# A change to a kernel

A Trainium2 kernel in raw Bass. Each change is traced through the code before it is run; then its result is given, and at the end why.

## The inputs

From the reference program:

~~~python
kernel_name = 'mk_adj_resnorm_d1_adj_r2_4123bd'
_drawn_inputs = setup_inputs
def setup_inputs(seed: int=0):
    np.random.seed(seed)
    _w = jnp.asarray
    def _rec_inputs():
        import jax
        import jax.numpy as jnp
        _gk = jax.random.key(seed)
        x = 7.22e-05 + 1 * jax.random.normal(jax.random.fold_in(_gk, 1), (64, 128, 128), jnp.float32)
        _w = (1.0 + jnp.arange(128, dtype=jnp.float32)) ** (-0.5)
        _w = _w / _w.mean()
        _pij = jnp.clip(0.015625 * _w[:, None] * _w[None, :], 0.0, 1.0)
        _a = jax.random.uniform(jax.random.fold_in(_gk, 2), (64, 128, 128)) < _pij
        _af = _a.astype(jnp.float32)
        adj = _af
        _nm = jnp.ones((64, 128), dtype=bool)
        nodemask = jnp.where(_nm, 1.0, 0.0).astype(jnp.float32)
        return (x, adj, nodemask)
    x, adj, nodemask = _rec_inputs()
    def _L0_gnn_setup():
        import jax, jax.numpy as jnp
        import numpy as np
        B, N, D, C, L = (64, 256, 128, 128, 5)
        EDGE_P = 0.02
        def _gru_cell(m, h, w_ih, w_hh, b_ih, b_hh):
            gi = m @ w_ih.T + b_ih
            gh = h @ w_hh.T + b_hh
            i_r, i_z, i_n = jnp.split(gi, 3, axis=-1)
            h_r, h_z, h_n = jnp.split(gh, 3, axis=-1)
            r = jax.nn.sigmoid(i_r + h_r)
            z = jax.nn.sigmoid(i_z + h_z)
            n = jnp.tanh(i_n + r * h_n)
            return (1.0 - z) * n + z * h
        key = jax.random.key(seed)
        ks = jax.random.split(key, 8)
        x = jax.random.normal(ks[0], (B, N, D), dtype=jnp.float32)
        adj = (jax.random.uniform(ks[1], (B, N, N)) < EDGE_P).astype(jnp.float32)
        mask = jnp.ones((B, N), dtype=jnp.float32)
        s = 1.0 / np.sqrt(C).astype(np.float32)
        weight = jax.random.uniform(ks[2], (L, C, C), minval=-s, maxval=s, dtype=jnp.float32)
        w_ih = jax.random.uniform(ks[3], (3 * C, C), minval=-s, maxval=s, dtype=jnp.float32)
        w_hh = jax.random.uniform(ks[4], (3 * C, C), minval=-s, maxval=s, dtype=jnp.float32)
        b_ih = jax.random.uniform(ks[5], (3 * C,), minval=-s, maxval=s, dtype=jnp.float32)
        b_hh = jax.random.uniform(ks[6], (3 * C,), minval=-s, maxval=s, dtype=jnp.float32)
        return dict(x=x, adj=adj, mask=mask, weight=weight, w_ih=w_ih, w_hh=w_hh, b_ih=b_ih, b_hh=b_hh)
    _L0_gnn_all = _L0_gnn_setup()
    _L0_gnn_in = {k: v for k, v in _L0_gnn_all.items() if k in ('weight', 'w_ih', 'w_hh', 'b_ih', 'b_hh')}
    del _L0_gnn_all
    return {'x': x, 'adj': adj, 'nodemask': nodemask, 'L0_gnn_weight': _L0_gnn_in['weight'], 'L0_gnn_w_ih': _L0_gnn_in['w_ih'], 'L0_gnn_w_hh': _L0_gnn_in['w_hh'], 'L0_gnn_b_ih': _L0_gnn_in['b_ih'], 'L0_gnn_b_hh': _L0_gnn_in['b_hh']}
def setup_inputs(seed=0):
    import zlib
    import numpy as np
    out = dict(_drawn_inputs(seed))
    spreads = {}
    factors = {}
    for name, (base, spread) in spreads.items():
        noise = np.random.default_rng([zlib.crc32(name.encode()), seed]).standard_normal(out[name].shape)
        drawn = base * np.exp(spread * noise) if base else spread * noise
        out[name] = jnp.asarray(drawn.astype(out[name].dtype))
    for name, factor in factors.items():
        out[name] = (out[name] * factor).astype(out[name].dtype)
    return out
~~~

## The kernel

This version passes the check below. Parts that the changes do not touch are left out, as marked.

~~~python
import concourse.bass as bass
from concourse import mybir
from contextlib import ExitStack
def gated_graph_layers(
    nc: bass.Bass,
    x: bass.AP,
    xT: bass.AP,
    adj: bass.AP,
    weightT: bass.AP,
    w_T: bass.AP,
    columns: bass.AP,
    out: bass.AP,
):
    fp32 = mybir.dt.float32
    fp16 = mybir.dt.float16
    i32 = mybir.dt.int32
    ALU = mybir.AluOpType
    ACT = mybir.ActivationFunctionType
    AX = mybir.AxisListType
    RMAX = bass.bass_isa.ReduceOp.max
    ds = bass.ds
    GRAPHS, N, C = x.shape
    LAYERS = weightT.shape[0]
    GATES = 3
    PER_TILE = 4
    W = PER_TILE * N
    TILES = 4
    GROUPS = GRAPHS // (PER_TILE * TILES)
    STEPS = LAYERS * TILES
    LAST = LAYERS - 1
    PAD = TILES
    LN_EPS = 1e-5
    GR, GZ, GN = 0, 1, 2
    EXP_ONE = float(1 << 23)
    TOP = 14
    PEAK = TILES + 5
    PEAK_ALL = PEAK + 1
    SCALES_IN = PEAK + 3
    START = PEAK + 4
    NORM = TILES + 5
    STORE = NORM + 2
    RELOAD = 3
    NORM_DVE, NORM_ACT, NORM_POOL = (0, 1), (2,), (3,)
    LEAD = 2 * TILES
    def after(base, step):
        return base + (step + 1 + LEAD)
    def after_tile(group, t):
        return group * TILES + (t + 1 + LEAD)
    def tile_slots(first):
        return range(first, first + 2 * TILES, 2)
    def layer(step):
        return (step % STEPS) // TILES
    ctx = ExitStack()
    with ctx:
        def sb(name, shape, dt=fp32):
            return ctx.enter_context(nc.sbuf_tensor(name, shape, dt))
        def ps(name):
            return ctx.enter_context(nc.psum_tensor(name, [128, W], fp32))
        def sem(name):
            return ctx.enter_context(nc.semaphore(name))
# ... lines 61 to 63 left out
        BIH, BHH, MASKS = 0, GATES, 2 * GATES
        columns_sb = sb("columns_sb", [128, MASKS + GRAPHS + TILES * PER_TILE])
        bias_rz = sb("bias_rz", [128, 2])
        whh_hi = sb("whh_hi", [128, GATES * C], fp16)
        whh_lo = sb("whh_lo", [128, GATES * C], fp16)
        u_hi = [sb(f"u_hi{l}", [128, GATES * C], fp16) for l in range(LAYERS)]
        u_lo = [sb(f"u_lo{l}", [128, GATES * C], fp16) for l in range(LAYERS)]
        ident = sb("ident", [128, 128])
        w_peak = sb("w_peak", [128, 3])
        w_peaks = sb("w_peaks", [128, 3])
        w_bound = sb("w_bound", [128, 1])
        w_exp = sb("w_exp", [128, 1], i32)
        omega = sb("omega", [128, 1])
        omega_u = sb("omega_u", [128, 1])
        w_cols = sb("w_cols", [128, 2])
        nodes = sb("nodes", [128, (PAD + GROUPS * TILES) * W])
        xT_sb = [sb(f"xT_sb{t}", [128, W + 1]) for t in range(TILES)]
        adj_sb = [sb(f"adj_sb{t}", [128, W]) for t in range(TILES)]
        A = [sb(f"A{t}", [128, W], fp16) for t in range(TILES)]
        NEG, SIG, BHN, INV, OUT, MSK = 0, 1, 2, 3, 4, 5
        next_scale = sb("next_scale", [128, TILES, MSK + PER_TILE])
        scale = [sb(f"scale{t}", [128, MSK + PER_TILE]) for t in range(TILES)]
        peak = sb("peak", [128, TILES])
        peaks = sb("peaks", [128, TILES])
# ... lines 88 to 101 left out
        COLS = TILES * PER_TILE
# ... lines 103 to 112 left out
        P_hn, P_r, P_in, P_z = ps("P_hn"), ps("P_r"), ps("P_in"), ps("P_z")
        P_agg = [ps("P_agg0"), ps("P_agg1")]
        P_T = [ps("P_T0"), ps("P_T1")]
        fold_bank = [P_hn, P_in, P_z, P_T[0], P_T[1]]
        s_w, s_weight, s_columns = sem("s_w"), sem("s_weight"), sem("s_columns")
        s_load = [sem(f"s_load{t}") for t in range(TILES)]
        s_adj = [sem(f"s_adj{t}") for t in range(TILES)]
        s_nodes = [sem(f"s_nodes{t}") for t in range(TILES)]
        s_stored = [sem(f"s_stored{t}") for t in range(TILES)]
        s_node = [sem(f"s_node{t}") for t in range(TILES)]
        s_fill, s_ident, s_zeroed, s_bias = sem("s_fill"), sem("s_ident"), sem("s_zeroed"), sem("s_bias")
        s_fold, s_wpeak, s_wpeaks, s_wchain, s_omega = sem("s_fold"), sem("s_wpeak"), sem("s_wpeaks"), sem("s_wchain"), sem("s_omega")
        s_whi, s_wlo, s_wcols = sem("s_whi"), sem("s_wlo"), sem("s_wcols")
        s_hn, s_r, s_in, s_z, s_agg = sem("s_hn"), sem("s_r"), sem("s_in"), sem("s_z"), sem("s_agg")
        s_rsig, s_zsig, s_ntanh, s_ghi = sem("s_rsig"), sem("s_zsig"), sem("s_ntanh"), sem("s_ghi")
        s_t, s_u, s_v, s_h, s_glo, s_hhi = sem("s_t"), sem("s_u"), sem("s_v"), sem("s_h"), sem("s_glo"), sem("s_hhi")
        s_e, s_hlo = sem("s_e"), sem("s_hlo")
        s_A, s_peak, s_peaks, s_schain, s_scale, s_start, s_live = (
            sem("s_A"), sem("s_peak"), sem("s_peaks"), sem("s_schain"), sem("s_scale"), sem("s_start"), sem("s_live"))
        s_T, s_unscaled, s_total, s_stats, s_norm = sem("s_T"), sem("s_unscaled"), sem("s_total"), sem("s_stats"), sem("s_norm")
        s_finished, s_norm_dve, s_norm_act = sem("s_finished"), sem("s_norm_dve"), sem("s_norm_act")
        s_chain, s_rstd = sem("s_chain"), sem("s_rstd")
        SCALES = 2
        def node_cols(tile):
            return ds((tile + PAD) * W, W)
        def gate(ap, g):
            return ap[:, g * C:(g + 1) * C]
        def graph(ap, b):
            return ap[:, b * N:(b + 1) * N]
        def hi(ap):
            return ap[:, 0:W]
        def lo(ap):
            return ap[:, W:2 * W]
        def column(ap, c):
            return ap[:, c:c + 1]
        def products(engine, group, t):
            tile = group * TILES + t
            engine.tensor_tensor(next_scale[:, t, BHN:OUT + 1:2], next_scale[:, t, SIG:INV + 1:2], w_cols[:, :], ALU.mult)
            engine.tensor_scalar(next_scale[:, t, MSK:MSK + PER_TILE], columns_sb[:, ds(tile * PER_TILE + MASKS, PER_TILE)],
                                 next_scale[:, t, INV:INV + 1], None, ALU.mult).then_inc(s_scale, 1)
        block = ctx.enter_context(nc.Block())
        @block.sync
        def _(sp):
            def load_state(group, t):
                g0 = group * (TILES * PER_TILE) + t * PER_TILE
                sp.dma_start(xT_sb[t][:, 0:W].rearrange("c (b n) -> c b n", b=PER_TILE),
                             xT[ds(g0, PER_TILE), :, :].rearrange("b c n -> c b n")).then_inc(s_load[t], 16)
            def load_adjacency(group, t):
                g0 = group * (TILES * PER_TILE) + t * PER_TILE
                sp.dma_start(adj_sb[t][:, :].rearrange("i (b j) -> i b j", b=PER_TILE),
                             adj[ds(g0, PER_TILE), :, :].rearrange("b i j -> i b j")).then_inc(s_adj[t], 16)
            def load_nodes(group, t):
                g0 = group * (TILES * PER_TILE) + t * PER_TILE
                sp.dma_start(nodes[:, node_cols(group * TILES + t)].rearrange("n (b c) -> n b c", b=PER_TILE),
                             x[ds(g0, PER_TILE), :, :].rearrange("b n c -> n b c")).then_inc(s_nodes[t], 16)
            def reload_tile(group, t):
                sp.wait_ge(s_h, after(group * STEPS, t))
                load_state(group + 1, t)
                load_adjacency(group + 1, t)
                load_nodes(group + 1, t)
            def store_tile(group, t, last=False):
                sp.wait_ge(s_norm, after_tile(group, t))
                if last:
                    sp.wait_ge(s_norm_dve, t + 1)
                    sp.wait_ge(s_norm_act, t + 1)
                g0 = group * (TILES * PER_TILE) + t * PER_TILE
                sp.dma_start(out[ds(g0, PER_TILE), :, :].rearrange("b n c -> n b c"),
                             total[t][:, :].rearrange("n (b c) -> n b c", b=PER_TILE)).then_inc(s_stored[t], 16)
            def to_nodes(base, step):
                t = step % TILES
                sp.wait_ge(s_hlo, after(base, step))
                sp.nop(nofuse=True)
                sp.dma_start_transpose(h_nodes[t][:, :].rearrange("n (b c) -> n b c", b=2 * PER_TILE),
                                       h_parts[t][:, :]).then_inc(s_node[t], 16)
            def group_slots(g, first=False, last=False):
                for k in range(STEPS):
                    to_nodes(g * STEPS, k + TILES - 2)
                    if RELOAD <= k < RELOAD + TILES and not last:
                        reload_tile(g, k - RELOAD)
                    if STORE <= k < STORE + TILES and not first:
                        store_tile(g - 1, k - STORE)
# ... lines 194 to 226 left out
        def _(pe):
            def three_pass(bank, w_hi, w_lo, m_hi, m_lo, first, last):
                nc.tensor.matmul(bank[:, :], w_hi, m_hi, start=first, stop=False)
                nc.tensor.matmul(bank[:, :], w_hi, m_lo, start=False, stop=False)
                return nc.tensor.matmul(bank[:, :], w_lo, m_hi, start=False, stop=last)
            def aggregate(base, group, step):
                t = step % TILES
                pe.wait_ge(s_node[t], (group * LAYERS + (layer(step) + 1)) * 16)
                if layer(step) == 0:
                    pe.wait_ge(s_A, after_tile(group, t))
                pe.wait_ge(s_glo, after(base, step - 2))
                for b in range(PER_TILE):
                    nc.tensor.matmul(graph(P_agg[step % 2], b), graph(hi(h_nodes[t]), b), graph(A[t], b),
                                     start=True, stop=False)
                    mm = nc.tensor.matmul(graph(P_agg[step % 2], b), graph(lo(h_nodes[t]), b), graph(A[t], b),
                                          start=False, stop=True)
                mm.then_inc(s_agg, 1)
            def transpose(base, group, step):
                t = step % TILES
                pe.wait_ge(s_h, after(base, step))
                pe.wait_ge(s_unscaled, after_tile(group, t - 2))
                for b in range(PER_TILE):
                    mm = nc.tensor.transpose(graph(P_T[t % 2], b), graph(hT[t], b), ident[:, :])
                mm.then_inc(s_T, 1)
            def slot(base, group, k):
                t, i, l = k % TILES, k % 2, layer(k)
                h = hi(h_parts[t]), lo(h_parts[t])
                g = g_hi[i][:, :], g_lo[i][:, :]
                pe.wait_ge(s_hlo, after(base, k))
                pe.wait_ge(s_t, after(base, k - 1))
                three_pass(P_hn, gate(whh_hi, GN), gate(whh_lo, GN), *h, True, True).then_inc(s_hn, 1)
                pe.wait_ge(s_rsig, after(base, k - 1))
                three_pass(P_r, gate(whh_hi, GR), gate(whh_lo, GR), *h, True, False)
                pe.wait_ge(s_glo, after(base, k))
                three_pass(P_r, gate(u_hi[l], GR), gate(u_lo[l], GR), *g, False, True).then_inc(s_r, 1)
                pe.wait_ge(s_u, after(base, k - 1))
                three_pass(P_in, gate(u_hi[l], GN), gate(u_lo[l], GN), *g, True, True).then_inc(s_in, 1)
                if layer(k - 2) == LAST:
                    transpose(base, group + (k - 2) // STEPS, k - 2)
                pe.wait_ge(s_zsig, after(base, k - 1))
                three_pass(P_z, gate(whh_hi, GZ), gate(whh_lo, GZ), *h, True, False)
                aggregate(base, group + (k + 1) // STEPS, k + 1)
                three_pass(P_z, gate(u_hi[l], GZ), gate(u_lo[l], GZ), *g, False, True).then_inc(s_z, 1)
            for s in (s_hn, s_r, s_in, s_z, s_agg):
                pe.sem_inc(s, LEAD)
            pe.sem_inc(s_T, LEAD - 2)
            pe.wait_ge(s_w, 16)
            pe.wait_ge(s_weight, 16)
            pe.wait_ge(s_fill, 1)
            for l in range(LAYERS):
                nc.tensor.matmul(fold_bank[l][:, 0:GATES * C], wT_sb[:, l, :], wih_sb,
                                 start=True, stop=True).then_inc(s_fold, 1)
            aggregate(0, 0, 0)
            pe.wait_ge(s_wlo, 2)
            pe.wait_ge(s_ident, 1)
            with pe.Fori(0, GROUPS) as g:
                for k in range(STEPS):
                    slot(g * STEPS, g, k)
            end = GROUPS * STEPS
            transpose(end, GROUPS - 1, -2)
            transpose(end, GROUPS - 1, -1)
        @block.scalar
        def _(act):
            def z_gate(base, step):
                act.wait_ge(s_e, after(base, step - 2))
                act.wait_ge(s_v, after(base, step - 2))
                act.wait_ge(s_z, after(base, step))
                nc.scalar.activation(z_sb[step % 2][:, :], P_z[:, :], ACT.Sigmoid, bias=column(bias_rz, 1),
                                     scale=column(scale[step % TILES], OUT)).then_inc(s_zsig, 1)
            def r_gate(base, group, step):
                if layer(step) == 0:
                    act.wait_ge(s_live, after_tile(group, step % TILES))
                act.wait_ge(s_r, after(base, step))
                act.wait_ge(s_t, after(base, step - 2))
                nc.scalar.activation(r_sb[step % 2][:, :], P_r[:, :], ACT.Sigmoid, bias=column(bias_rz, 0),
                                     scale=column(scale[step % TILES], OUT)).then_inc(s_rsig, 1)
            def n_gate(base, step):
                act.wait_ge(s_u, after(base, step))
                act.wait_ge(s_v, after(base, step - 2))
                nc.scalar.activation(n_sb[step % 2][:, :], u_sb[step % 2][:, :], ACT.Tanh, bias=column(columns_sb, BIH + GN),
                                     scale=column(scale[step % TILES], OUT)).then_inc(s_ntanh, 1)
            def aggregate_high(base, step):
                act.wait_ge(s_agg, after(base, step))
                act.wait_ge(s_z, after(base, step - 2))
                nc.scalar.copy(g_hi[step % 2][:, :], P_agg[step % 2][:, :]).then_inc(s_ghi, 1)
            def scaled_start(group, t):
                act.wait_ge(s_load[t], group * 16 + 16)
                act.wait_ge(s_scale, after_tile(group, t))
                nc.scalar.activation(xT_sb[t][:, 0:W], xT_sb[t][:, 0:W], ACT.Copy,
                                     scale=next_scale[:, t, SIG:SIG + 1]).then_inc(s_start, 1)
            def first_start(t):
                act.wait_ge(s_schain, (t + 1 if t < 2 else TILES) * SCALES)
                nc.scalar.activation(xT_sb[t][:, 0:W], xT_sb[t][:, 0:W], ACT.Copy,
                                     scale=next_scale[:, t, SIG:SIG + 1]).then_inc(s_start, 1)
            def unscale(group, t):
                act.wait_ge(s_stored[t], group * 16 + 32)
                act.wait_ge(s_T, after_tile(group, t))
                for b in range(PER_TILE):
                    ins = nc.scalar.activation(graph(total[t], b), graph(P_T[t % 2], b), ACT.Copy,
                                               scale=column(scale[t], MSK + b))
                ins.then_inc(s_unscaled, 1)
            for s in (s_rsig, s_ntanh, s_ghi, s_start):
                act.sem_inc(s, LEAD)
# ... lines 330 to 368 left out
        def _(dve):
            def minus_change(base, step):
                i = step % 2
                dve.wait_ge(s_ntanh, after(base, step))
                dve.wait_ge(s_zsig, after(base, step))
                nc.vector.scalar_tensor_tensor(out=v_sb[i][:, :], in0=z_sb[i][:, :], scalar=-1.0, in1=n_sb[i][:, :],
                                               op0=ALU.add, op1=ALU.mult).then_inc(s_v, 1)
            def state_high(base, group, step):
                t = step % TILES
                if layer(step) == 0:
                    dve.wait_ge(s_start, after_tile(group, t))
                    src = xT_sb[t]
                else:
                    dve.wait_ge(s_h, after(base, step - TILES))
                    src = hT[t]
                dve.wait_ge(s_z, after(base, step - TILES))
                dve.wait_ge(s_agg, after(base, step - TILES))
                nc.vector.tensor_copy(hi(h_parts[t]), src[:, 0:W]).then_inc(s_hhi, 1)
            def new_state(base, group, step):
                t, i = step % TILES, step % 2
                dve.wait_ge(s_v, after(base, step))
                dve.wait_ge(s_e, after(base, step))
                dve.wait_ge(s_hlo, after(base, step))
                if layer(step) == 0:
                    dve.wait_ge(s_T, after_tile(group + step // STEPS - 1, t))
                nc.vector.scalar_tensor_tensor(out=hT[t][:, :], in0=v_sb[i][:, :], scalar=column(scale[t], NEG),
                                               in1=e_sb[i][:, :], op0=ALU.mult, op1=ALU.add).then_inc(s_h, 1)
            def reset_hidden(base, group, step):
                i = step % 2
                if layer(step) == 0:
                    dve.wait_ge(s_live, after_tile(group, step % TILES))
                dve.wait_ge(s_hn, after(base, step))
                dve.wait_ge(s_rsig, after(base, step))
                nc.vector.scalar_tensor_tensor(out=t_sb[i][:, :], in0=P_hn[:, :], scalar=column(scale[step % TILES], BHN),
                                               in1=r_sb[i][:, :], op0=ALU.add, op1=ALU.mult).then_inc(s_t, 1)
            def candidate(base, step):
                i = step % 2
                dve.wait_ge(s_in, after(base, step))
                dve.wait_ge(s_t, after(base, step))
                dve.wait_ge(s_ntanh, after(base, step - 2))
                nc.vector.tensor_tensor(u_sb[i][:, :], P_in[:, :], t_sb[i][:, :], ALU.add).then_inc(s_u, 1)
            def aggregate_low(base, step):
                i = step % 2
                dve.wait_ge(s_ghi, after(base, step))
                nc.vector.tensor_tensor(g_lo[i][:, :], P_agg[i][:, :], g_hi[i][:, :], ALU.subtract).then_inc(s_glo, 1)
            def adjacency(base, group, t, step):
                dve.wait_ge(s_adj[t], group * 16 + 16)
                dve.wait_ge(s_agg, after(base, step - TILES))
                nc.vector.tensor_scalar(A[t][:, :], adj_sb[t][:, :], 0.0, 1.0 / N, ALU.not_equal, ALU.mult).then_inc(s_A, 1)
            def largest(group, t):
                dve.wait_ge(s_load[t], group * 16 + 16)
                dve.wait_ge(s_peaks, after_tile(group - 1, t))
                nc.vector.tensor_reduce(column(peak, t), xT_sb[t][:, :], AX.X, ALU.max,
                                        apply_absolute_value=True).then_inc(s_peak, 1)
            def sigmas(group, t, count=1):
                tile, cols = group * TILES + t, slice(t, t + count)
                def chained(ins, done):
                    ins.then_inc(s_schain, count)
                    dve.wait_ge(s_schain, tile * SCALES + count * done)
                dve.wait_ge(s_peaks, after_tile(group, t + count - 1))
                dve.wait_ge(s_live, after_tile(group - 1, t + count - 1))
                chained(nc.vector.tensor_scalar(exps[:, cols], peaks[:, cols].bitcast(i32), 1.0 / EXP_ONE, None,
                                                ALU.mult), 1)
                nc.vector.tensor_scalar(next_scale[:, cols, SIG].bitcast(i32), exps[:, cols], -EXP_ONE,
                                        (254 + TOP) * EXP_ONE, ALU.mult, ALU.add)
                nc.vector.tensor_scalar(next_scale[:, cols, NEG].bitcast(i32), exps[:, cols], -EXP_ONE,
                                        (254 + TOP - 256) * EXP_ONE, ALU.mult, ALU.add)
                chained(nc.vector.tensor_scalar(next_scale[:, cols, INV].bitcast(i32), exps[:, cols], EXP_ONE,
                                                -TOP * EXP_ONE, ALU.mult, ALU.add), SCALES)
            def finish(t):
                dve.wait_ge(s_stored[t], 16 * GROUPS + 16)
                dve.wait_ge(s_nodes[t], 16 * GROUPS + 16)
                dve.wait_ge(s_T, after_tile(GROUPS - 1, t))
                x0 = ((GROUPS - 1) * TILES + t + PAD) * W
                for b in range(PER_TILE):
                    ins = nc.vector.scalar_tensor_tensor(out=graph(total[t], b), in0=graph(P_T[t % 2], b),
                                                         scalar=column(scale[t], MSK + b),
                                                         in1=nodes[:, x0 + b * N:x0 + (b + 1) * N],
                                                         op0=ALU.mult, op1=ALU.add)
                ins.then_inc(s_finished, 1)
                dve.wait_ge(s_finished, 1)
            def row_stats(group, t, finished=False):
                if not finished:
                    dve.wait_ge(s_total, after_tile(group, t))
                dve.wait_ge(s_rstd, group + 1)
                for b in range(PER_TILE):
                    ins = nc.vector.bn_stats(stats[:, t * PER_TILE + b, :], graph(total[t], b))
                ins.then_inc(s_stats, 1)
            MOMENTS, GUESS, NEWTON = 3, 1, 3
            CHAIN = MOMENTS + GUESS + 3 * NEWTON
            def chained(ins, count, done):
                ins.then_inc(s_chain, 1)
                dve.wait_ge(s_chain, count * CHAIN + done)
            def moments(count):
                dve.wait_ge(s_stats, after_tile(count, -1))
                even, odd = stats[:, :, 1], stats[:, :, 4]
                nc.vector.tensor_tensor(square_sum[:, :], stats[:, :, 2], stats[:, :, 5], ALU.add)
                nc.vector.tensor_tensor(mean_sum[:, :], even, odd, ALU.add)
                chained(nc.vector.tensor_tensor(mean_gap[:, :], even, odd, ALU.subtract), count, 1)
                nc.vector.tensor_scalar(var_eps[:, :], square_sum[:, :], 1.0 / C, LN_EPS, ALU.mult, ALU.add)
                chained(nc.vector.tensor_tensor(gap_square[:, :], mean_gap[:, :], mean_gap[:, :], ALU.mult), count, 2)
                chained(nc.vector.scalar_tensor_tensor(out=var_eps[:, :], in0=gap_square[:, :], scalar=0.25,
                                                       in1=var_eps[:, :], op0=ALU.mult, op1=ALU.add), count, MOMENTS)
            def first_guess(count):
                dve.wait_ge(s_norm, after_tile(count - 2, TILES - 1))
                nc.vector.tensor_scalar(minus_half[:, :], var_eps[:, :], -0.5, None, ALU.mult)
                chained(nc.vector.tensor_scalar(rstd[:, :].bitcast(i32), var_eps[:, :].bitcast(i32), -0.5,
                                                float(0x5F3759DF), ALU.mult, ALU.add), count, MOMENTS + GUESS)
            def newton_step(count, i):
                done = MOMENTS + GUESS + i * NEWTON
                chained(nc.vector.tensor_tensor(newton[:, :], rstd[:, :], rstd[:, :], ALU.mult), count, done + 1)
                chained(nc.vector.tensor_tensor(newton[:, :], newton[:, :], minus_half[:, :], ALU.mult), count, done + 2)
                chained(nc.vector.scalar_tensor_tensor(out=rstd[:, :], in0=newton[:, :], scalar=1.5, in1=rstd[:, :],
                                                       op0=ALU.add, op1=ALU.mult), count, done + 3)
            def mean_shift(count):
                nc.vector.scalar_tensor_tensor(out=shift[:, :], in0=mean_sum[:, :], scalar=-0.5, in1=rstd[:, :],
                                               op0=ALU.mult, op1=ALU.mult).then_inc(s_rstd, 1)
            for s in (s_t, s_u, s_glo, s_A, s_peak, s_scale):
                dve.sem_inc(s, LEAD)
            dve.sem_inc(s_hhi, LEAD)
            dve.sem_inc(s_v, LEAD - 1)
            dve.sem_inc(s_h, LEAD - 2)
            dve.sem_inc(s_stats, LEAD - 4)
            for t in range(TILES):
                nc.vector.memset(xT_sb[t][:, W:W + 1], 1.0)
            for ap in (P_T[1][:, GATES * C:W], P_z[:, GATES * C:W], total[0][:, :], v_sb[0][:, :],
                       *[scale[t][:, :] for t in range(TILES)]):
                ins = nc.vector.memset(ap, 0.0)
            ins.then_inc(s_fill, 1)
            dve.wait_ge(s_fill, 1)
            largest(0, 0)
            dve.wait_ge(s_w, 16)
            nc.vector.tensor_reduce(w_peak[:, 0:2], w_sb[:, :, :], AX.X, ALU.max, apply_absolute_value=True)
            sigmas(0, 0)
            largest(0, 1)
            dve.wait_ge(s_weight, 16)
            nc.vector.tensor_reduce(w_peak[:, 2:3], wT_sb[:, :, :], AX.XY, ALU.max,
                                    apply_absolute_value=True).then_inc(s_wpeak, 1)
            state_high(0, 0, 0)
            def w_chained(ins, done):
                ins.then_inc(s_wchain, 1)
                dve.wait_ge(s_wchain, done)
            def u_low(l):
                dve.wait_ge(s_whi, l + 2)
                nc.vector.scalar_tensor_tensor(out=u_lo[l][:, :], in0=fold_bank[l][:, 0:GATES * C], scalar=omega_u[:, :],
                                               in1=u_hi[l][:, :], op0=ALU.mult, op1=ALU.subtract).then_inc(s_wlo, 1)
            dve.wait_ge(s_wpeaks, 1)
            w_chained(nc.vector.scalar_tensor_tensor(out=w_bound[:, :], in0=w_peaks[:, 2:3], scalar=float(N * C),
                                                     in1=w_peaks[:, 0:1], op0=ALU.mult, op1=ALU.mult), 1)
            w_chained(nc.vector.tensor_tensor(w_bound[:, :], w_bound[:, :], w_peaks[:, 1:2], ALU.max), 2)
            w_chained(nc.vector.tensor_scalar(w_bound[:, :], w_bound[:, :], 2.0 ** -60, None, ALU.max), 3)
            w_chained(nc.vector.tensor_scalar(w_exp[:, :], w_bound[:, :].bitcast(i32), 1.0 / EXP_ONE, None, ALU.mult), 4)
            nc.vector.tensor_scalar(omega[:, :].bitcast(i32), w_exp[:, :], -EXP_ONE, (254 + TOP) * EXP_ONE, ALU.mult, ALU.add)
            w_chained(nc.vector.tensor_scalar(w_cols[:, 1:2].bitcast(i32), w_exp[:, :], EXP_ONE, -TOP * EXP_ONE,
                                              ALU.mult, ALU.add), 5)
            nc.vector.tensor_scalar(omega_u[:, :], omega[:, :], float(N), None, ALU.mult).then_inc(s_omega, 1)
            dve.wait_ge(s_columns, 16)
            nc.vector.tensor_tensor(w_cols[:, 0:1], column(columns_sb, BHH + GN), omega[:, :], ALU.mult).then_inc(s_wcols, 1)
            sigmas(0, 1)
            adjacency(0, 0, 0, 0)
            dve.wait_ge(s_whi, 1)
            nc.vector.scalar_tensor_tensor(out=whh_lo[:, :], in0=whh_sb, scalar=omega[:, :], in1=whh_hi[:, :],
                                           op0=ALU.mult, op1=ALU.subtract).then_inc(s_wlo, 1)
            state_high(0, 0, 1)
            for l in range(2):
                u_low(l)
            for t in range(2, TILES):
                largest(0, t)
            for l in range(2, LAYERS - 1):
                u_low(l)
            aggregate_low(0, 0)
            sigmas(0, 2, TILES - 2)
            u_low(LAYERS - 1)
            adjacency(0, 0, 1, 1)
            with dve.Fori(0, GROUPS) as g:
                base = g * STEPS
                for k in range(STEPS):
                    new_state(base, g, k - 2)
                    state_high(base, g + (k + TILES - 2) // STEPS, k + TILES - 2)
                    if k in tile_slots(PEAK):
                        largest(g + 1, (k - PEAK) // 2)
                    if k in tile_slots(SCALES_IN):
                        sigmas(g + 1, (k - SCALES_IN) // 2)
                        products(nc.vector, g + 1, (k - SCALES_IN) // 2)
                    if k == NORM - 5:
                        moments(g)
                    if k == NORM - 4:
                        first_guess(g)
# ... lines 557 to 583 left out
            for t in range(TILES):
                for b in NORM_DVE:
                    col = t * PER_TILE + b
                    ins = nc.vector.tensor_scalar(graph(total[t], b), graph(total[t], b), column(rstd, col),
                                                  column(shift, col), ALU.mult, ALU.add)
                ins.then_inc(s_norm_dve, 1)
        @block.gpsimd
        def _(pool):
            def keep_part(base, step):
                t, i = step % TILES, step % 2
                src = xT_sb[t] if layer(step) == 0 else hT[t]
                pool.wait_ge(s_h, after(base, step - 2))
                pool.wait_ge(s_zsig, after(base, step))
                nc.gpsimd.tensor_tensor(e_sb[i][:, :], z_sb[i][:, :], src[:, 0:W], ALU.mult).then_inc(s_e, 1)
            def state_low(base, step):
                t = step % TILES
                src = xT_sb[t] if layer(step) == 0 else hT[t]
                pool.wait_ge(s_hhi, after(base, step))
                nc.gpsimd.tensor_tensor(lo(h_parts[t]), src[:, 0:W], hi(h_parts[t]), ALU.subtract).then_inc(s_hlo, 1)
            def peak_of_all(t, count=1):
                nc.gpsimd.partition_all_reduce(peaks[:, t:t + count], peak[:, t:t + count], 128,
                                               RMAX).then_inc(s_peaks, count)
            def wait_for_live(base, group, t, step):
                pool.wait_ge(s_scale, after_tile(group, t))
                pool.wait_ge(s_start, after_tile(group, t))
                pool.wait_ge(s_h, after(base, step - TILES))
                pool.wait_ge(s_unscaled, after_tile(group - 1, t))
            def make_live(t):
                nc.gpsimd.tensor_copy(scale[t][:, :], next_scale[:, t, :]).then_inc(s_live, 1)
            def residual(group, t):
                pool.wait_ge(s_nodes[t], group * 16 + 32)
                pool.wait_ge(s_unscaled, after_tile(group, t))
                nc.gpsimd.tensor_tensor(total[t][:, :], total[t][:, :], nodes[:, node_cols(group * TILES + t)],
                                        ALU.add).then_inc(s_total, 1)
            def normalize(t, graphs=range(PER_TILE)):
                for b in graphs:
                    col = t * PER_TILE + b
                    ins = nc.gpsimd.tensor_scalar(graph(total[t], b), graph(total[t], b), column(rstd, col),
                                                  column(shift, col), ALU.mult, ALU.add)
                ins.then_inc(s_norm, 1)
            pool.sem_inc(s_e, LEAD - 1)
            pool.sem_inc(s_total, LEAD - 3)
            pool.sem_inc(s_norm, LEAD - TILES)
            for s in (s_hlo, s_peaks, s_live):
                pool.sem_inc(s, LEAD)
            for ap in (hT[TILES - 1][:, :], n_sb[1][:, :], e_sb[0][:, :], stats[:, :, :], columns_sb[:, MASKS + GRAPHS:]):
                nc.gpsimd.memset(ap, 0.0)
            nc.gpsimd.memset(ident[:, :], 0.0).then_inc(s_zeroed, 1)
            pool.wait_ge(s_zeroed, 1)
            for t in range(2):
                pool.wait_ge(s_peak, after_tile(0, t))
                peak_of_all(t)
            pool.wait_ge(s_wpeak, 1)
            nc.gpsimd.partition_all_reduce(w_peaks[:, :], w_peak[:, :], 128, RMAX).then_inc(s_wpeaks, 1)
            nc.gpsimd.affine_select(out=ident[:, :], in_=ident[:, :], compare_op=ALU.not_equal, fill=1.0,
                                    base=0, pattern=[[-1, 128]], channel_multiplier=1).then_inc(s_ident, 1)
            for t in range(2):
                state_low(0, t)
            pool.wait_ge(s_peak, after_tile(0, TILES - 1))
            peak_of_all(2, TILES - 2)
            pool.wait_ge(s_columns, 16)
            nc.gpsimd.tensor_tensor(bias_rz[:, :], columns_sb[:, BIH:BIH + 2], columns_sb[:, BHH:BHH + 2],
                                    ALU.add).then_inc(s_bias, 1)
            pool.wait_ge(s_wcols, 1)
            for t in range(2):
                products(nc.gpsimd, 0, t)
            pool.wait_ge(s_fill, 1)
            pool.wait_ge(s_scale, after_tile(0, 0))
            make_live(0)
            pool.wait_ge(s_schain, TILES * SCALES)
            for t in range(2, TILES):
                products(nc.gpsimd, 0, t)
            nc.gpsimd.memset(nodes[:, 0:PAD * W], 0.0).then_inc(s_zeroed, 1)
            pool.wait_ge(s_zeroed, 2)
            with pool.Fori(0, GROUPS) as g:
                base = g * STEPS
                for k in range(STEPS):
                    state_low(base, k + TILES - 2)
                    if k in tile_slots(PEAK_ALL):
                        pool.wait_ge(s_peak, after_tile(g + 1, (k - PEAK_ALL) // 2))
                    if k == NORM:
                        pool.wait_ge(s_rstd, g + 1)
                    keep_part(base, k - 1)
                    if layer(k + 1) == 0:
                        wait_for_live(base, g + (k + 1) // STEPS, (k + 1) % TILES, k + 1)
                        pool.nop(nofuse=True)
                        make_live((k + 1) % TILES)
                    if layer(k - 3) == LAST:
                        residual(g + (k - 3) // STEPS, (k - 3) % TILES)
                    if k in tile_slots(PEAK_ALL):
                        peak_of_all((k - PEAK_ALL) // 2)
                    if NORM <= k < NORM + TILES:
                        normalize(k - NORM)
            end = GROUPS * STEPS
            keep_part(end, -1)
            for t in range(1, TILES - 1):
                residual(GROUPS - 1, t)
            pool.wait_ge(s_rstd, GROUPS + 1)
            for t in range(TILES):
                normalize(t, NORM_POOL)
def kernel(x, adj, nodemask, L0_gnn_weight, L0_gnn_w_ih, L0_gnn_w_hh, L0_gnn_b_ih, L0_gnn_b_hh):
# ... lines 685 to 701 left out
    for name, a in laid_out.items():
        a = np.ascontiguousarray(a)
        arrays[f"in_{name}"] = a
        args.append(nc.dram_tensor(f"in_{name}", a.shape, mb.dt.from_np(a.dtype), kind="ExternalInput").ap())
    args.append(nc.dram_tensor("out_h", x.shape, mb.dt.from_np(x.dtype), kind="ExternalOutput").ap())
# ... lines 707 to 710 left out
~~~

## The check

Each version is built for the chip and then run in the instruction-level simulator with its race detector on. The run must end, and the outputs must be finite and agree with the reference within bounds. A version can fail by a data race, a semaphore race, a deadlock, NaN or inf, wrong values, a read of memory that it has not written, or a refusal by the build. The simulator fills memory that was never written with NaN and refuses most reads of bytes that still belong to an earlier tile.

## Change 1, to the kernel above

~~~diff
--- before.py
+++ after.py
@@ -17,7 +17,6 @@
     ALU = mybir.AluOpType
     ACT = mybir.ActivationFunctionType
     AX = mybir.AxisListType
-    RMAX = bass.bass_isa.ReduceOp.max
     ds = bass.ds
     GRAPHS, N, C = x.shape
     LAYERS = weightT.shape[0]
@@ -69,6 +68,8 @@
         u_hi = [sb(f"u_hi{l}", [128, GATES * C], fp16) for l in range(LAYERS)]
         u_lo = [sb(f"u_lo{l}", [128, GATES * C], fp16) for l in range(LAYERS)]
         ident = sb("ident", [128, 128])
+        col_no = sb("col_no", [128, 32])
+        row_no = sb("row_no", [128, 32])
         w_peak = sb("w_peak", [128, 3])
         w_peaks = sb("w_peaks", [128, 3])
         w_bound = sb("w_bound", [128, 1])
@@ -120,6 +121,7 @@
         s_nodes = [sem(f"s_nodes{t}") for t in range(TILES)]
         s_stored = [sem(f"s_stored{t}") for t in range(TILES)]
         s_node = [sem(f"s_node{t}") for t in range(TILES)]
+        s_spread, s_wspread, s_eye = sem("s_spread"), sem("s_wspread"), sem("s_eye")
         s_fill, s_ident, s_zeroed, s_bias = sem("s_fill"), sem("s_ident"), sem("s_zeroed"), sem("s_bias")
         s_fold, s_wpeak, s_wpeaks, s_wchain, s_omega = sem("s_fold"), sem("s_wpeak"), sem("s_wpeaks"), sem("s_wchain"), sem("s_omega")
         s_whi, s_wlo, s_wcols = sem("s_whi"), sem("s_wlo"), sem("s_wcols")
@@ -248,6 +250,14 @@
                 for b in range(PER_TILE):
                     mm = nc.tensor.transpose(graph(P_T[t % 2], b), graph(hT[t], b), ident[:, :])
                 mm.then_inc(s_T, 1)
+            def spread_peak(bank, cols, t):
+                return nc.tensor.transpose(bank[:, cols * 128:(cols + 1) * 128],
+                                           column(peak, t).to_broadcast([128, 128]), ident[:, :])
+            def spread_peaks(group, t):
+                pe.wait_ge(s_peak, after_tile(group, t))
+                pe.wait_ge(s_unscaled, after_tile(group - 2, TILES - 1))
+                pe.wait_ge(s_peaks, after_tile(group, t - 2))
+                spread_peak(P_T[t % 2], t // 2, t).then_inc(s_spread, 1)
             def slot(base, group, k):
                 t, i, l = k % TILES, k % 2, layer(k)
                 h = hi(h_parts[t]), lo(h_parts[t])
@@ -261,6 +271,10 @@
                 three_pass(P_r, gate(u_hi[l], GR), gate(u_lo[l], GR), *g, False, True).then_inc(s_r, 1)
                 pe.wait_ge(s_u, after(base, k - 1))
                 three_pass(P_in, gate(u_hi[l], GN), gate(u_lo[l], GN), *g, True, True).then_inc(s_in, 1)
+                if k in tile_slots(PEAK_ALL):
+                    spread_peaks(group + 1, (k - PEAK_ALL) // 2)
+                if k == STEPS - 2:
+                    pe.wait_ge(s_peaks, after_tile(group + 1, TILES - 1))
                 if layer(k - 2) == LAST:
                     transpose(base, group + (k - 2) // STEPS, k - 2)
                 pe.wait_ge(s_zsig, after(base, k - 1))
@@ -270,15 +284,33 @@
             for s in (s_hn, s_r, s_in, s_z, s_agg):
                 pe.sem_inc(s, LEAD)
             pe.sem_inc(s_T, LEAD - 2)
+            pe.sem_inc(s_spread, LEAD)
+            pe.wait_ge(s_ident, 1)
+            pe.wait_ge(s_peak, after_tile(0, 0))
+            spread_peak(P_agg[1], 0, 0).then_inc(s_spread, 1)
+            pe.wait_ge(s_wpeak, 1)
+            for c in range(3):
+                mm = nc.tensor.transpose(graph(P_r, c), column(w_peak, c).to_broadcast([128, 128]), ident[:, :])
+            mm.then_inc(s_wspread, 1)
             pe.wait_ge(s_w, 16)
             pe.wait_ge(s_weight, 16)
             pe.wait_ge(s_fill, 1)
             for l in range(LAYERS):
                 nc.tensor.matmul(fold_bank[l][:, 0:GATES * C], wT_sb[:, l, :], wih_sb,
                                  start=True, stop=True).then_inc(s_fold, 1)
+                if l == 1:
+                    pe.wait_ge(s_peak, after_tile(0, 1))
+                    spread_peak(P_agg[0], 1, 1).then_inc(s_spread, 1)
+            pe.wait_ge(s_peak, after_tile(0, TILES - 1))
+            pe.wait_ge(s_peaks, after_tile(0, 0))
+            for t in range(2, TILES):
+                mm = spread_peak(P_agg[1], t, t)
+            mm.then_inc(s_spread, TILES - 2)
+            pe.wait_ge(s_peaks, after_tile(0, 1))
             aggregate(0, 0, 0)
             pe.wait_ge(s_wlo, 2)
-            pe.wait_ge(s_ident, 1)
+            pe.wait_ge(s_wpeaks, 1)
+            pe.wait_ge(s_peaks, after_tile(0, TILES - 1))
             with pe.Fori(0, GROUPS) as g:
                 for k in range(STEPS):
                     slot(g * STEPS, g, k)
@@ -420,6 +452,14 @@
                 dve.wait_ge(s_peaks, after_tile(group - 1, t))
                 nc.vector.tensor_reduce(column(peak, t), xT_sb[t][:, :], AX.X, ALU.max,
                                         apply_absolute_value=True).then_inc(s_peak, 1)
+            def peak_of_all(group, t):
+                dve.wait_ge(s_spread, after_tile(group, t))
+                nc.vector.tensor_reduce(column(peaks, t), graph(P_T[t % 2], t // 2), AX.X, ALU.max).then_inc(s_peaks, 1)
+            def first_peaks(bank, t, count=1):
+                dve.wait_ge(s_spread, after_tile(0, t + count - 1))
+                nc.vector.tensor_reduce(peaks[:, t:t + count],
+                                        bank[:, t * 128:(t + count) * 128].rearrange("p (c k) -> p c k", c=count),
+                                        AX.X, ALU.max).then_inc(s_peaks, count)
             def sigmas(group, t, count=1):
                 tile, cols = group * TILES + t, slice(t, t + count)
                 def chained(ins, done):
@@ -489,22 +529,37 @@
             dve.sem_inc(s_v, LEAD - 1)
             dve.sem_inc(s_h, LEAD - 2)
             dve.sem_inc(s_stats, LEAD - 4)
-            for t in range(TILES):
+            dve.sem_inc(s_peaks, LEAD)
+            def eyed(ins, done):
+                ins.then_inc(s_eye, 1)
+                dve.wait_ge(s_eye, done)
+            nc.vector.memset(xT_sb[0][:, W:W + 1], 1.0)
+            eyed(nc.vector.memset(col_no[:, 0:1], 0.0), 1)
+            for i in range(5):
+                eyed(nc.vector.tensor_scalar(col_no[:, 1 << i:2 << i], col_no[:, 0:1 << i], float(1 << i), None, ALU.add), i + 2)
+            eyed(nc.vector.transpose(row_no[:, :], col_no[:, :]), 7)
+            dve.wait_ge(s_zeroed, 1)
+            for q in range(0, 128, 32):
+                ins = nc.vector.tensor_scalar(ident[q:q + 32, q:q + 32], col_no[q:q + 32, :], row_no[q:q + 32, 0:1],
+                                              None, ALU.is_equal)
+            ins.then_inc(s_ident, 1)
+            largest(0, 0)
+            for t in range(1, TILES):
                 nc.vector.memset(xT_sb[t][:, W:W + 1], 1.0)
             for ap in (P_T[1][:, GATES * C:W], P_z[:, GATES * C:W], total[0][:, :], v_sb[0][:, :],
                        *[scale[t][:, :] for t in range(TILES)]):
                 ins = nc.vector.memset(ap, 0.0)
             ins.then_inc(s_fill, 1)
             dve.wait_ge(s_fill, 1)
-            largest(0, 0)
+            first_peaks(P_agg[1], 0)
+            sigmas(0, 0)
             dve.wait_ge(s_w, 16)
             nc.vector.tensor_reduce(w_peak[:, 0:2], w_sb[:, :, :], AX.X, ALU.max, apply_absolute_value=True)
-            sigmas(0, 0)
-            largest(0, 1)
+            state_high(0, 0, 0)
             dve.wait_ge(s_weight, 16)
             nc.vector.tensor_reduce(w_peak[:, 2:3], wT_sb[:, :, :], AX.XY, ALU.max,
                                     apply_absolute_value=True).then_inc(s_wpeak, 1)
-            state_high(0, 0, 0)
+            largest(0, 1)
             def w_chained(ins, done):
                 ins.then_inc(s_wchain, 1)
                 dve.wait_ge(s_wchain, done)
@@ -512,6 +567,9 @@
                 dve.wait_ge(s_whi, l + 2)
                 nc.vector.scalar_tensor_tensor(out=u_lo[l][:, :], in0=fold_bank[l][:, 0:GATES * C], scalar=omega_u[:, :],
                                                in1=u_hi[l][:, :], op0=ALU.mult, op1=ALU.subtract).then_inc(s_wlo, 1)
+            dve.wait_ge(s_wspread, 1)
+            nc.vector.tensor_reduce(w_peaks[:, :], P_r[:, 0:3 * 128].rearrange("p (c k) -> p c k", c=3), AX.X,
+                                    ALU.max).then_inc(s_wpeaks, 1)
             dve.wait_ge(s_wpeaks, 1)
             w_chained(nc.vector.scalar_tensor_tensor(out=w_bound[:, :], in0=w_peaks[:, 2:3], scalar=float(N * C),
                                                      in1=w_peaks[:, 0:1], op0=ALU.mult, op1=ALU.mult), 1)
@@ -524,6 +582,7 @@
             nc.vector.tensor_scalar(omega_u[:, :], omega[:, :], float(N), None, ALU.mult).then_inc(s_omega, 1)
             dve.wait_ge(s_columns, 16)
             nc.vector.tensor_tensor(w_cols[:, 0:1], column(columns_sb, BHH + GN), omega[:, :], ALU.mult).then_inc(s_wcols, 1)
+            first_peaks(P_agg[0], 1)
             sigmas(0, 1)
             adjacency(0, 0, 0, 0)
             dve.wait_ge(s_whi, 1)
@@ -536,8 +595,9 @@
                 largest(0, t)
             for l in range(2, LAYERS - 1):
                 u_low(l)
+            first_peaks(P_agg[1], 2, TILES - 2)
+            sigmas(0, 2, TILES - 2)
             aggregate_low(0, 0)
-            sigmas(0, 2, TILES - 2)
             u_low(LAYERS - 1)
             adjacency(0, 0, 1, 1)
             with dve.Fori(0, GROUPS) as g:
@@ -547,6 +607,8 @@
                     state_high(base, g + (k + TILES - 2) // STEPS, k + TILES - 2)
                     if k in tile_slots(PEAK):
                         largest(g + 1, (k - PEAK) // 2)
+                    if k in tile_slots(PEAK_ALL + 1):
+                        peak_of_all(g + 1, (k - PEAK_ALL - 1) // 2)
                     if k in tile_slots(SCALES_IN):
                         sigmas(g + 1, (k - SCALES_IN) // 2)
                         products(nc.vector, g + 1, (k - SCALES_IN) // 2)
@@ -600,9 +662,6 @@
                 src = xT_sb[t] if layer(step) == 0 else hT[t]
                 pool.wait_ge(s_hhi, after(base, step))
                 nc.gpsimd.tensor_tensor(lo(h_parts[t]), src[:, 0:W], hi(h_parts[t]), ALU.subtract).then_inc(s_hlo, 1)
-            def peak_of_all(t, count=1):
-                nc.gpsimd.partition_all_reduce(peaks[:, t:t + count], peak[:, t:t + count], 128,
-                                               RMAX).then_inc(s_peaks, count)
             def wait_for_live(base, group, t, step):
                 pool.wait_ge(s_scale, after_tile(group, t))
                 pool.wait_ge(s_start, after_tile(group, t))
@@ -624,23 +683,13 @@
             pool.sem_inc(s_e, LEAD - 1)
             pool.sem_inc(s_total, LEAD - 3)
             pool.sem_inc(s_norm, LEAD - TILES)
-            for s in (s_hlo, s_peaks, s_live):
+            for s in (s_hlo, s_live):
                 pool.sem_inc(s, LEAD)
+            nc.gpsimd.memset(ident[:, :], 0.0).then_inc(s_zeroed, 1)
             for ap in (hT[TILES - 1][:, :], n_sb[1][:, :], e_sb[0][:, :], stats[:, :, :], columns_sb[:, MASKS + GRAPHS:]):
                 nc.gpsimd.memset(ap, 0.0)
-            nc.gpsimd.memset(ident[:, :], 0.0).then_inc(s_zeroed, 1)
-            pool.wait_ge(s_zeroed, 1)
-            for t in range(2):
-                pool.wait_ge(s_peak, after_tile(0, t))
-                peak_of_all(t)
-            pool.wait_ge(s_wpeak, 1)
-            nc.gpsimd.partition_all_reduce(w_peaks[:, :], w_peak[:, :], 128, RMAX).then_inc(s_wpeaks, 1)
-            nc.gpsimd.affine_select(out=ident[:, :], in_=ident[:, :], compare_op=ALU.not_equal, fill=1.0,
-                                    base=0, pattern=[[-1, 128]], channel_multiplier=1).then_inc(s_ident, 1)
             for t in range(2):
                 state_low(0, t)
-            pool.wait_ge(s_peak, after_tile(0, TILES - 1))
-            peak_of_all(2, TILES - 2)
             pool.wait_ge(s_columns, 16)
             nc.gpsimd.tensor_tensor(bias_rz[:, :], columns_sb[:, BIH:BIH + 2], columns_sb[:, BHH:BHH + 2],
                                     ALU.add).then_inc(s_bias, 1)
@@ -659,8 +708,6 @@
                 base = g * STEPS
                 for k in range(STEPS):
                     state_low(base, k + TILES - 2)
-                    if k in tile_slots(PEAK_ALL):
-                        pool.wait_ge(s_peak, after_tile(g + 1, (k - PEAK_ALL) // 2))
                     if k == NORM:
                         pool.wait_ge(s_rstd, g + 1)
                     keep_part(base, k - 1)
@@ -670,8 +717,6 @@
                         make_live((k + 1) % TILES)
                     if layer(k - 3) == LAST:
                         residual(g + (k - 3) // STEPS, (k - 3) % TILES)
-                    if k in tile_slots(PEAK_ALL):
-                        peak_of_all((k - PEAK_ALL) // 2)
                     if NORM <= k < NORM + TILES:
                         normalize(k - NORM)
             end = GROUPS * STEPS
~~~

### Trace

1. The diff, in order.
- `RMAX` goes. `col_no` and `row_no` ([128, 32] fp32) and `s_spread`, `s_wspread`, `s_eye` are added.
- PE gains `spread_peak(s)`: fp32 transposes of a broadcast `peak` column into P_T in the loop and into P_agg in the prologue. `w_peak` columns go into P_r. New waits appear at k == 18, after the folds and before the loop.
- DVE seeds `s_peaks`, builds `ident`, gains `peak_of_all` and `first_peaks`, and its prologue is reordered.
- Pool loses the all-reduces, the `affine_select`, its waits on `s_peak`, `s_wpeak` and `s_zeroed` 1, and the `s_peaks` seed. Its `ident` memset moves first.

2. Is `ident` right? `col_no[:, 0]` is 0. For i = 0..4, columns 1, 2:4, 4:8, 8:16 and 16:32 become the lower half plus 1, 2, 4, 8, 16, so column j holds j. `s_eye` runs 1, then 2..6, then 7 for the transpose, and each step waits. By 32x32 blocks, `row_no[q+a, b] = col_no[q+b, a] = a`. `is_equal` on each diagonal block writes 1 where j = p mod 32. Off-diagonal zeros come from Pool, and `dve.wait_ge(s_zeroed, 1)` precedes the writes. The input, scalar and output of each block share a quadrant. The last of four in-order writes raises `s_ident`.

3. Does the transpose give the maximum? The input is in[p, j] = peak[p], so out[j, p] = peak[p] and every partition holds all 128 peaks. The reduce along X gives the global maximum. Peaks are already absolute. Types are fp32 throughout, PSUM is the output, and each output lies inside one 2 KiB bank. P_r takes columns 0:384 and is read as `(c k)` with c = 3, which matches `w_peaks[:, :]`.

4. `largest(0, 0)` now runs before `s_fill`. Is the tail column `xT_sb[0][:, W:W+1]` finished? Its memset precedes the `col_no` memset, whose completion is awaited through `s_eye` 1. Tiles 1..3 are set before `s_fill`, which is awaited before `largest(0, 1)`. `s_peaks` is 8 after the seed, against a need of 5. Closed.

5. Prologue, first pass, for deadlock. DVE sets `s_ident`, and `largest` makes `s_peak` 9. PE spreads into P_agg[1] column block 0, so `s_spread` is 8+1 = 9. `first_peaks(P_agg[1], 0)` makes `s_peaks` 9, and `sigmas(0, 0)` brings `s_schain` to 2, which ACT's `first_start(0)` needs. `state_high(0, 0, 0)` waits for `s_start` 9. The ACT prologue is partly left out, yet before the change this same wait stood ahead of `s_omega`, and everything DVE now postpones past it (`s_wpeak`, `largest(0, 1)`) serves `w_peaks` and `s_peak`.

6. PE then waits for `s_wpeak`, writes P_r and raises `s_wspread`. DVE does `largest(0, 1)` (`s_peak` 10), reads P_r, sets `s_wpeaks` and continues to `s_wcols`. PE folds l = 0, 1, sees 10, writes P_agg[0] block 1, and `s_spread` is 10. `first_peaks(P_agg[0], 1)` gives `s_peaks` 10. PE folds 2..4 without further DVE help, so `u_low(0..3)` can be fed. `largest(0, 2)` and `(0, 3)` give `s_peak` 12. PE, past `s_peaks` 9, writes blocks 2 and 3 of P_agg[1], and `s_spread` is 12. DVE's two-column read gives `s_peaks` 12.

7. Does moving `sigmas(0, 2, 2)` before `aggregate_low(0, 0)` close a cycle? `first_peaks(P_agg[1], 2, 2)` needs PE to pass the folds and `s_peak` 12, both before `aggregate(0, 0, 0)`. That aggregate needs `s_peaks` 10, `s_A` 9 and `s_node[0]` 16, all earlier work. `s_schain` goes 4, 6, 8 as `tile * SCALES + count * done` asks. No cycle.

8. Prologue bank conflicts. P_agg[1] is rewritten only after `s_peaks` 9. P_agg[0] goes to the aggregate only after 10. P_r and P_agg[1] are used in the loop only after `s_wpeaks` 1 and `s_peaks` 12. Their next accumulation groups open with `start=True`, so bits set by transposes do not matter.

9. The removed Pool waits leave a suspicion. The memsets of `e_sb[0]`, `n_sb[1]`, `hT[3]` and `stats` now follow the `s_zeroed` increment, and DVE no longer waits for Pool's `s_peaks`. `new_state(-2)` reads `e_sb[0]` with `s_e` ≥ 7, already met by `pool.sem_inc(s_e, LEAD - 1)`, which orders nothing. Is another path left?

10. Before the loop DVE runs `aggregate_low(0, 0)`, waiting for `s_ghi` 9. ACT's `aggregate_high` waits for `s_agg` 9, PE for `s_node[0]` 16, and that DMA for `s_hlo` 9. The ninth count is `state_low(0, 0)` finishing on Pool, queued after those memsets. The Trainium skill's GPSIMD page says each Q7 core serves its own partitions and starts an instruction after finishing its share of the former, with completion requiring all eight, so the memsets have landed. The suspicion closes with that chain. Pool's own `keep_part(-1)` read of `hT[3]` stays on the same partitions and follows `s_zeroed` 2.

11. Loop slots: PEAK = 9, so `largest` runs at 9, 11, 13, 15; the spreads at 10, 12, 14, 16; `peak_of_all` at 11, 13, 15, 17; `sigmas` at 12, 14, 16, 18. With g = 0, t = 0: `largest` makes `s_peak` 13, PE waits for `after_tile(1, 0)` = 13, `s_spread` becomes 13, and DVE makes `s_peaks` 13, awaited by `sigmas(1, 0)`. The middle trip t = 2 at slot 14 needs `s_peaks` 13 and shares P_T[0]. The last, t = 3, yields 16.

12. Does a spread overwrite a state transpose in P_T? The last ones before slot 10 are steps -2 and -1. `after_tile(group - 2, TILES - 1)` with group = g+1 is unscale (g-1, 3); at g = 0 it is 8. In the other direction, k == 18 waits for `s_peaks` at `after_tile(g+1, 3)` before step 16 writes P_T[0]. ACT's later unscale waits for that transpose, so ACT and DVE cannot read one bank together.

13. Deadlock in the loop: slot 10 has already waited for `s_u` of step 9 and needs DVE's `largest` at 9. DVE at 11 needs only PE's slot 10 spread. PE at 18 needs DVE's 17, while the transpose beside it needs `new_state(16)` at DVE's 18. Unscale (g-1, 3) needs earlier transposes and stores. The hidden part of the DVE loop is not guessed at, but these edges all point backwards.

14. Reuse of `peak` and the last trip. `largest` waits for the previous group's `s_peaks`, raised by a reduce that itself waited for PE's `s_spread`, so PE's reading is finished. At g = 3 the surplus group 4 uses the same counts. Tail transposes and `finish` come after the k == 18 wait.

15. Remaining places: `w_peak` is complete at `s_wpeak`, since the later reduce raises it. `s_peaks` is incremented only by DVE and `s_spread` only by PE, so no wait has rival increments. SBUF grows by 256 bytes per partition.

16. Weighing: no fault found. The riskiest new access is DVE's first read of `e_sb[0]`, closed by `dve.wait_ge(s_ghi, after(base, step))` through `s_hlo`. Next is the P_T sharing, closed by `pe.wait_ge(s_peaks, after_tile(group + 1, TILES - 1))` and the `s_unscaled` wait. What remains is the unseen ACT prologue and the builder's view of the fp32 block transpose and broadcast operand. The forecast is a pass.

Verdict before the run: it passes the check (chance of passing: 84 in 100).

### Result

The version passed the check. It also gave the right result on a Trainium2 chip.

## Why change 1 passed

A near version failed with a data race:

~~~text
PsumBankConflict: PSUM bank conflict (core 0): DVE READ(P_agg1) and the earlier PE WRITE(P_agg1) both use PSUM bank 5, partitions 0-31, and nothing orders them: the earlier instruction is PE instruction #11 and engine DVE is only synchronized with PE instructions through #10.
Prior Instruction I-522 :  PE Matmult wait:S[s_peak]>=12 out=[dt.float32@P_agg1_set+384:[[512, 128], [1, 128]]] in=[dt.float32@ident_set:[[128, 128], [1, 128]], dt.float32@peak_set+3:[[4, 128], [0, 128]]] start_tensor_calc=True stop_tensor_calc=True is_transpose=True tile_size=(128, 128) tile_position=(0, 0)  update:S[s_spread]++1
[cut]
~~~

From that version to this one (the hunks that bear on the fault; one other is left out):

~~~diff
--- before.py
+++ after.py
@@ -257,4 +257,5 @@
                 pe.wait_ge(s_peak, after_tile(group, t))
                 pe.wait_ge(s_unscaled, after_tile(group - 2, TILES - 1))
+                pe.wait_ge(s_peaks, after_tile(group, t - 2))
                 spread_peak(P_T[t % 2], t // 2, t).then_inc(s_spread, 1)
             def slot(base, group, k):
@@ -298,7 +299,13 @@
                 nc.tensor.matmul(fold_bank[l][:, 0:GATES * C], wT_sb[:, l, :], wih_sb,
                                  start=True, stop=True).then_inc(s_fold, 1)
-                if 1 <= l < TILES:
-                    pe.wait_ge(s_peak, after_tile(0, l))
-                    spread_peak(P_agg[1], l, l).then_inc(s_spread, 1)
+                if l == 1:
+                    pe.wait_ge(s_peak, after_tile(0, 1))
+                    spread_peak(P_agg[0], 1, 1).then_inc(s_spread, 1)
+            pe.wait_ge(s_peak, after_tile(0, TILES - 1))
+            pe.wait_ge(s_peaks, after_tile(0, 0))
+            for t in range(2, TILES):
+                mm = spread_peak(P_agg[1], t, t)
+            mm.then_inc(s_spread, TILES - 2)
+            pe.wait_ge(s_peaks, after_tile(0, 1))
             aggregate(0, 0, 0)
             pe.wait_ge(s_wlo, 2)
@@ -449,7 +456,9 @@
                 dve.wait_ge(s_spread, after_tile(group, t))
                 nc.vector.tensor_reduce(column(peaks, t), graph(P_T[t % 2], t // 2), AX.X, ALU.max).then_inc(s_peaks, 1)
-            def first_peak(t):
-                dve.wait_ge(s_spread, after_tile(0, t))
-                nc.vector.tensor_reduce(column(peaks, t), graph(P_agg[1], t), AX.X, ALU.max).then_inc(s_peaks, 1)
+            def first_peaks(bank, t, count=1):
+                dve.wait_ge(s_spread, after_tile(0, t + count - 1))
+                nc.vector.tensor_reduce(peaks[:, t:t + count],
+                                        bank[:, t * 128:(t + count) * 128].rearrange("p (c k) -> p c k", c=count),
+                                        AX.X, ALU.max).then_inc(s_peaks, count)
             def sigmas(group, t, count=1):
                 tile, cols = group * TILES + t, slice(t, t + count)
@@ -574,5 +583,5 @@
             dve.wait_ge(s_columns, 16)
             nc.vector.tensor_tensor(w_cols[:, 0:1], column(columns_sb, BHH + GN), omega[:, :], ALU.mult).then_inc(s_wcols, 1)
-            first_peak(1)
+            first_peaks(P_agg[0], 1)
             sigmas(0, 1)
             adjacency(0, 0, 0, 0)
@@ -587,6 +596,5 @@
             for l in range(2, LAYERS - 1):
                 u_low(l)
-            for t in range(2, TILES):
-                first_peak(t)
+            first_peaks(P_agg[1], 2, TILES - 2)
             sigmas(0, 2, TILES - 2)
             aggregate_low(0, 0)
~~~

The easiest place to break is a PE transpose into a PSUM bank that DVE is still reducing. Disjoint columns do not help: the Trainium skill's PSUM page says TensorE and VectorE may not touch one bank and quadrant at once, and the message enforces this.

The near version issued `spread_peak(P_agg[1], l, l)` for l = 1 to 3 with waits on `s_peak` only. I-522 is the one at column 384, tile 3, waiting for `s_peak` 12. The DVE side is likely `first_peak(2)`, which waited for `s_spread` 11 and not for the twelfth count; the message names only the buffer.

The passing version puts tile 1 in P_agg[0]. It holds tiles 2 and 3 back with `pe.wait_ge(s_peaks, after_tile(0, 0))`, which is 9, met when DVE has finished reading block 0. Both later transposes precede one `then_inc(s_spread, TILES - 2)`, and one two-column `first_peaks(P_agg[1], 2, TILES - 2)` waits for 12. `pe.wait_ge(s_peaks, after_tile(0, 1))` frees P_agg[0] for the aggregate. In the loop `pe.wait_ge(s_peaks, after_tile(group, t - 2))` does the same for P_T; a run without only that wait was not run.

The trace in hindsight. Step 6 decided it: PE writes blocks 2 and 3 of P_agg[1], `s_spread` is 12, and DVE's two-column read waits for that count. Step 16 ranked `e_sb[0]` first and P_T second, and left P_agg[1], the bank in the near version's message, out of the ranking, though steps 6 and 8 had closed it.

False: step 13, "DVE at 11 needs only PE's slot 10 spread"; that slot also runs `new_state` for step 9, which waits on `s_v`, `s_e` and `s_hlo`, and `state_high`, which waits on `s_z` and `s_agg`.

Steps 5, 10 and 13 rested partly on left-out ACT, sync and DVE lines. The result settles the doubts about the fp32 block transpose and the broadcast operand.

To carry over. When a change makes PE write a PSUM bank that DVE reads in pieces, check that each later PE write to that bank waits for the DVE read of the earlier piece, or that this read waits for the later PE write, even where the columns are disjoint.
